# A change to a kernel

A Trainium2 kernel in raw Bass. Each change is traced through the code before it is run; then its result is given, and at the end why.

## The reference

~~~python
import numpy as np
import jax
import jax.numpy as jnp
def _softmax(x, axis=-1):
    return jax.nn.softmax(x, axis=axis)
def _gelu(x):
    return jax.nn.gelu(x, approximate=True)
def _silu(x):
    return jax.nn.silu(x)
def _sigmoid(x):
    return jax.nn.sigmoid(x)
def _layernorm(x, axis=-1, eps=1e-05):
    m = jnp.mean(x, axis=axis, keepdims=True)
    v = jnp.var(x, axis=axis, keepdims=True)
    return (x - m) / jnp.sqrt(v + eps)
def _scatter_add(tgt, idx, src, axis=0):
    return tgt.at[idx].add(src)
def _segment_sum(src, seg, n):
    return jax.ops.segment_sum(src, seg, n)
kernel_name = 'mk_adj_ffn_d1_adj_r2_43191f'
def setup_inputs(seed: int=0):
    np.random.seed(seed)
    _w = jnp.asarray
    def _rec_inputs():
        import jax
        import jax.numpy as jnp
        _gk = jax.random.key(seed)
        x = 7.22e-05 + 1 * jax.random.normal(jax.random.fold_in(_gk, 1), (2048, 256), jnp.float32)
        _a = jax.random.bernoulli(jax.random.fold_in(_gk, 2), 0.000976562, (2048, 2048))
        _a = jnp.logical_or(_a, jnp.eye(2048, dtype=bool))
        _af = _a.astype(jnp.float32)
        _af = _af * jax.random.uniform(jax.random.fold_in(_gk, 3), (2048, 2048), jnp.float32, 0.05, 1)
        adj = _af
        return (x, adj)
    x, adj = _rec_inputs()
    def _L0_gnn_setup():
        import jax, jax.numpy as jnp
        import numpy as np
        N = 8192
        F_IN = 256
        F_OUT = 256
        key = jax.random.key(seed)
        k = jax.random.split(key, 6)
        h = jax.random.normal(k[0], (N, F_IN), dtype=jnp.float32)
        adj = jax.random.uniform(k[1], (N, N), dtype=jnp.float32)
        W_neigh = jax.random.normal(k[2], (F_OUT, F_IN), dtype=jnp.float32) * (1.0 / np.sqrt(F_IN))
        b_neigh = jax.random.normal(k[3], (F_OUT,), dtype=jnp.float32) * 0.01
        W_self = jax.random.normal(k[4], (F_OUT, F_IN), dtype=jnp.float32) * (1.0 / np.sqrt(F_IN))
        b_self = jax.random.normal(k[5], (F_OUT,), dtype=jnp.float32) * 0.01
        return {'h': h, 'adj': adj, 'W_neigh': W_neigh, 'b_neigh': b_neigh, 'W_self': W_self, 'b_self': b_self}
    _L0_gnn_all = _L0_gnn_setup()
    _L0_gnn_in = {k: v for k, v in _L0_gnn_all.items() if k in ('W_neigh', 'b_neigh', 'W_self', 'b_self')}
    del _L0_gnn_all
    def _L0_ffn_setup():
        import jax, jax.numpy as jnp
        import numpy as np
        D_MODEL = 256
        N_EXPERTS = 8
        D_FF = 1024
        TOP_K = 2
        B, S = (2, 1024)
        key = jax.random.key(seed)
        ks = jax.random.split(key, 4)
        init = lambda k, shape, fan_in: jax.random.normal(k, shape, jnp.float32) / np.float32(np.sqrt(fan_in))
        return {'x': jax.random.normal(ks[0], (B, S, D_MODEL), jnp.float32), 'Wg': init(ks[1], (D_MODEL, N_EXPERTS), D_MODEL), 'bg': jnp.zeros((N_EXPERTS,), jnp.float32), 'W1': init(ks[2], (N_EXPERTS, D_MODEL, D_FF), D_MODEL), 'b1': jnp.zeros((N_EXPERTS, D_FF), jnp.float32), 'W2': init(ks[3], (N_EXPERTS, D_FF, D_MODEL), D_FF), 'b2': jnp.zeros((N_EXPERTS, D_MODEL), jnp.float32)}
    _L0_ffn_all = _L0_ffn_setup()
    _L0_ffn_in = {k: v for k, v in _L0_ffn_all.items() if k in ('Wg', 'bg', 'W1', 'b1', 'W2', 'b2')}
    del _L0_ffn_all
    return {'x': x, 'adj': adj, 'L0_gnn_W_neigh': _L0_gnn_in['W_neigh'], 'L0_gnn_b_neigh': _L0_gnn_in['b_neigh'], 'L0_gnn_W_self': _L0_gnn_in['W_self'], 'L0_gnn_b_self': _L0_gnn_in['b_self'], 'L0_ffn_Wg': _L0_ffn_in['Wg'], 'L0_ffn_bg': _L0_ffn_in['bg'], 'L0_ffn_W1': _L0_ffn_in['W1'], 'L0_ffn_b1': _L0_ffn_in['b1'], 'L0_ffn_W2': _L0_ffn_in['W2'], 'L0_ffn_b2': _L0_ffn_in['b2']}
def reference(x, adj, L0_gnn_W_neigh, L0_gnn_b_neigh, L0_gnn_W_self, L0_gnn_b_self, L0_ffn_Wg, L0_ffn_bg, L0_ffn_W1, L0_ffn_b1, L0_ffn_W2, L0_ffn_b2):
    import jax
    import jax.numpy as jnp
    def _L0_gnn_ref(h, adj, W_neigh, b_neigh, W_self, b_self):
        import jax, jax.numpy as jnp
        import numpy as np
        N = 8192
        F_IN = 256
        F_OUT = 256
        deg = jnp.sum(adj, axis=1, keepdims=True) + 1e-05
        adj_norm = adj / deg
        h_neigh = adj_norm @ h
        out = h_neigh @ W_neigh.T + b_neigh + h @ W_self.T + b_self
        return jax.nn.relu(out)
    def _L0_ffn_ref(x, Wg, bg, W1, b1, W2, b2):
        import jax, jax.numpy as jnp
        import numpy as np
        D_MODEL = 256
        N_EXPERTS = 8
        D_FF = 1024
        TOP_K = 2
        B, S = (2, 1024)
        b, s, d = x.shape
        xt = x.reshape(-1, d)
        logits = xt @ Wg + bg
        probs = jax.nn.softmax(logits, axis=-1)
        top_p, top_i = jax.lax.top_k(probs, TOP_K)
        top_p = top_p / top_p.sum(axis=-1, keepdims=True)
        T = xt.shape[0]
        combine = jnp.zeros((T, N_EXPERTS), x.dtype).at[jnp.arange(T)[:, None], top_i].add(top_p)
        h = jax.nn.relu(jnp.einsum('td,edf->etf', xt, W1) + b1[:, None, :])
        y = jnp.einsum('etf,efd->etd', h, W2) + b2[:, None, :]
        out = jnp.einsum('te,etd->td', combine, y)
        return out.reshape(b, s, d)
    x = x + _L0_gnn_ref(_layernorm(x, axis=-1), adj, L0_gnn_W_neigh, L0_gnn_b_neigh, L0_gnn_W_self, L0_gnn_b_self)
    x = x + _L0_ffn_ref(_layernorm(x, axis=-1)[None], L0_ffn_Wg, L0_ffn_bg, L0_ffn_W1, L0_ffn_b1, L0_ffn_W2, L0_ffn_b2)[0]
    return x
_drawn_inputs = setup_inputs
def setup_inputs(seed=0):
    import zlib
    import numpy as np
    out = dict(_drawn_inputs(seed))
    spreads = {'L0_ffn_bg': (0.0, 0.1), 'L0_ffn_b1': (0.0, 0.1), 'L0_ffn_b2': (0.0, 0.1)}
    factors = {'L0_gnn_b_neigh': 3.613, 'L0_gnn_b_self': 3.109}
    for name, (base, spread) in spreads.items():
        noise = np.random.default_rng([zlib.crc32(name.encode()), seed]).standard_normal(out[name].shape)
        drawn = base * np.exp(spread * noise) if base else spread * noise
        out[name] = jnp.asarray(drawn.astype(out[name].dtype))
    for name, factor in factors.items():
        out[name] = (out[name] * factor).astype(out[name].dtype)
    return out
~~~

## The kernel

This version passes the check below. Parts that the changes do not touch are left out, as marked.

~~~python
from contextlib import ExitStack
import concourse.bass as bass
from concourse import mybir
F32 = mybir.dt.float32
F32R = mybir.dt.float32r
BF16 = mybir.dt.bfloat16
I32 = mybir.dt.int32
U32 = mybir.dt.uint32
ALU = mybir.AluOpType
ACT = mybir.ActivationFunctionType
AX = mybir.AxisListType
Rows = bass.IndirectOffsetOnAxis
P = 128
EPS = 1e-5
TOPK = 2
SLOT = 2 * P
NOWHERE = float(1 << 20)
def gnn_moe_kernel(nc, x, adj_t, wn_t, ws_t, b_neigh, b_self, wg, bg, w12, b1_t, b2, out):
    N, D = x.shape
    E, F = b1_t.shape[0], b1_t.shape[1] * b1_t.shape[2]
    T = N // P
    DC = D // P
    FC = F // P
    G1 = D + 2
# ... lines 25 to 38 stand in the diff
            return ctx.enter_context(nc.sbuf_tensor(name, shape, dt))
        def sem(name):
            return ctx.enter_context(nc.semaphore(name))
        def sems(name, n=2):
            return [sem(f"{name}{j}") for j in range(n)]
        ident = sb("ident", [P, P])
        upper = sb("upper", [P, P], BF16)
# ... lines 46 to 52 stand in the diff
        bias_s = sb("bias_s", [P, D])
        bias = sb("bias", [P, D])
# ... lines 55 to 60 left out
        adj_raw = sb("adj_raw", [P, 2, N])
        split = sb("split", [P, max(4 * WW, T * (G1 + D) + 4 * N)], F32R)
# ... lines 63 to 65 left out
        zr = sb("zr", [P, RING, RW])
# ... lines 67 to 72 left out
        hot_pos = sb("hot_pos", [P, TOPK, E])
# ... lines 74 to 76 left out
        base0 = sb("base0", [P, E])
        eps = sb("eps", [P, 1])
        warm = sb("warm", [P, 2])
        slot_i = sb("slot_i", [P, RING, TOPK], I32)
        thr = sb("thr", [P, 8])
        tri = sb("tri", [P, E, E])
        iota_s = sb("iota_s", [P, NS])
        tb8 = sb("tb8", [P, 2, E, E])
        cnt = sb("cnt", [P, 3, E])
# ... lines 86 to 100 stand in the diff
        kept = sb("kept", [P, 2, 2], I32)
        zg = sb("zg", [P, 2, 2, RW])
        h_raw = sb("h_raw", [P, 2, 2 * SLOT])
        h_hi = sb("h_hi", [P, FC, SLOT], F32R)
        h_lo = sb("h_lo", [P, FC, SLOT], F32R)
        ex = sb("ex", [P, 2])
        num = sb("num", [P, 2])
        den = sb("den", [P, 2])
        coef = sb("coef", [P, 2, 2])
        y_b = sb("y_b", [P, 2 * D])
# ... lines 111 to 113 left out
        def adj_split(b, part):
            at = T * (G1 + D) + (2 * b + part) * N
            return split[:, at:at + N]
        def w_split(b, part):
            return split[:, (2 * b + part) * WW:(2 * b + part + 1) * WW]
        gw_raw = y_c[:].rearrange("p b j d -> p (b j d)").rearrange("p (c f) -> p c f", c=DC)
        gw_hi = h_hi[:, 0:FC // 2, :].rearrange("p a t -> p (a t)").rearrange("p (c f) -> p c f", c=DC)
        gw_lo = h_hi[:, FC // 2:FC, :].rearrange("p a t -> p (a t)").rearrange("p (c f) -> p c f", c=DC)
        bank = [ctx.enter_context(nc.psum_tensor(f"bank{j}", [P, 512], F32)) for j in range(8)]
        x_in = sems("x_in", 4)
        gw_in, bias_in = sem("gw_in"), sem("bias_in")
        consts = sem("consts")
        ones_ready = sem("ones_ready")
        dve_own = sem("dve_own")
# ... lines 128 to 144 left out
        fill_ready = sem("fill_ready")
        first_fill, fill_out = sem("first_fill"), sem("fill_out")
        past_ready = sem("past_ready")
        w_in, b_in, row_in = sems("w_in"), sems("b_in"), sems("row_in")
        w_hi_ready, w_lo_ready = sem("w_hi_ready"), sem("w_lo_ready")
        zt_ps, zt_hi_ready, zt_lo_ready = sem("zt_ps"), sem("zt_hi_ready"), sem("zt_lo_ready")
        hid_ps, hid_relu, hid_hi, hid_lo = sem("hid_ps"), sem("hid_relu"), sem("hid_hi"), sem("hid_lo")
        ex_ready, coef_step = sem("ex_ready"), sem("coef_step")
        y_ps, y_biased, y_ready = sem("y_ps"), sem("y_biased"), sem("y_ready")
        y_added = sems("y_added")
        kept_ready = sem("kept_ready")
        passed = {e: sem(f"passed_{e}") for e in ("sp", "pool", "dve")}
        NQ = FC // 2
        RELUS = [2 + 6 * (q // 2) + 4 * (q % 2) for q in range(NQ)]
        CHOICE = 4
# ... lines 160 to 168 stand in the diff
                x_v = x.rearrange("(t p) d -> p t d", p=P)
                for j in range(4):
                    sp.dma_start(x_sb[:, 4 * j:4 * j + 4, :], x_v[:, 4 * j:4 * j + 4, :]).then_inc(x_in[j], 16)
                sp.dma_start(gw_raw[:, :, 0:D], wn_t.rearrange("(c p) f -> p c f", p=P)).then_inc(gw_in, 16)
                sp.dma_start(gw_raw[:, :, D:2 * D], ws_t.rearrange("(c p) f -> p c f", p=P)).then_inc(gw_in, 16)
                sp.dma_start(bias_n[:], b_neigh[None, :].to_broadcast([P, D])).then_inc(bias_in, 16)
                sp.dma_start(bias_s[:], b_self[None, :].to_broadcast([P, D])).then_inc(bias_in, 16)
                sp.dma_start(wg_sb[:], wg.rearrange("(c p) e -> p c e", p=P)).then_inc(bias_in, 16)
                sp.dma_start(bg_sb[:], bg[None, :].to_broadcast([P, E])).then_inc(bias_in, 16)
                for b in range(2):
                    sp.dma_start(adj_raw[:, b, :], adj_t[b]).then_inc(adj_in[b], 16)
# ... lines 180 to 185 stand in the diff
                def store(i, b):
                    sp.wait_ge(z_ready, i + 1)
                    sp.dma_start(out[bass.ds(i * P, P), :], x1[:, b, :]).then_inc(x1_out[b], 16)
                with sp.Fori(0, T // 2 - 2) as k:
                    for b in range(2):
                        store(2 * k + b, b)
                        sp.wait_ge(adj_lo, 4 * k + 2 * b + 6)
                        sp.dma_start(adj_raw[:, b, :], adj_t[bass.ds(2 * k + b + 4, 1)].rearrange("a p n -> (a p) n")).then_inc(adj_in[b], 16)
                for i in range(T - 4, T):
# ... lines 195 to 249 stand in the diff
            def _(pool):
                pool.memset(ones[:], 1.0).then_inc(ones_ready, 1)
                pool.memset(ident[:], 0.0)
                pool.memset(upper[:], 1.0)
                pool.memset(zr[:], 0.0)
                pool.memset(zeros[:], 0.0)
# ... lines 256 to 262 stand in the diff
                pool.iota(base0[:], [[CAP, E]], base=0, channel_multiplier=0, allow_small_or_imprecise_dtypes=True)
# ... lines 264 to 277 stand in the diff
                    for c in range(TOPK):
                        pool.wait_ge(row_out[r][c], 16 * k)
                    pool.tensor_copy(zr[:, r, TOKEN:TOKEN + 1].bitcast(I32), tokens[:, bass.ds(i, 1)])
                    pool.tensor_copy(zr[:, r, FIRST:FIRST + 1], top_i[:, b, 0:1])
                    pool.tensor_tensor(zr[:, r, DROP:DROP + 1], top[:, b, 1:2], top[:, b, 0:1], ALU.subtract).then_inc(tail_ready, 1)
# ... lines 283 to 285 left out
                    for c in range(TOPK):
                        pool.indirect_dma_start(rows, Rows(slot_i[:, r, c:c + 1], 0), zr[:, r, :],
                                                None).then_inc(row_out[r][c], 16)
                with pool.Fori(0, T // RING) as k:
                    for r in range(RING):
# ... lines 291 to 302 stand in the diff
                    for j in range(2):
# ... lines 304 to 315 stand in the diff
                act.activation(warm[:, 0:1], ones[:, 0:1], ACT.Sqrt)
                act.wait_ge(gw_in, 32)
                act.activation(gw_hi[:], gw_raw[:], ACT.Copy).then_inc(gw_split, 1)
                act.wait_ge(var_all, 1)
                act.activation(ln[:, 1, :], ln[:, 0, :], ACT.Sqrt).then_inc(std_all, 1)
                def rows_high(i, b):
                    act.wait_ge(ht_ps, i + 1)
                    act.activation(zt[:, 2 * D * b:2 * D * b + D], bank[b][:, 0:D], ACT.Copy).then_inc(ht_hi, 1)
                def features_high(i, b):
                    act.wait_ge(gs_ps, i + 1)
                    act.activation(g_hi[:, bass.ds(i, 1), 0:D], bank[2 + b][:, None, 0:D], ACT.Copy).then_inc(g_hi_ready, 1)
                def high(i, b, half, k):
                    act.wait_ge(adj_in[b], 16 * k + 16)
                    cols = slice(half * HALF, half * HALF + HALF)
                    act.activation(adj_split(b, 0)[:, cols], adj_raw[:, b, cols], ACT.Copy).then_inc(adj_hi, 1)
# ... lines 331 to 339 left out
                def root(i):
                    act.wait_ge(var_ready, i + 1)
                    act.activation(sm[:, 4:5], mv[:, 0, 1:2], ACT.Sqrt, bias=eps[:]).then_inc(std_ready, 1)
                def logits_in(i):
                    act.wait_ge(zt_r_ps, i + 1)
                    act.activation(ztf[:], bank[6][:, 0:D], ACT.Copy).then_inc(zt_r_sb, 1)
# ... lines 346 to 354 left out
                with act.Fori(1, T // 2 - 1) as k:
# ... lines 356 to 362 left out
                for i in (T - 2, T - 1):
                    logits_in(i - 1)
# ... lines 365 to 405 stand in the diff
                    if not isinstance(s, int) or s >= 2:
                        act.wait_ge(y_added[0], 16 * s - 16)
                        act.wait_ge(y_added[1], 16 * s - 16)
# ... lines 409 to 426 stand in the diff
                def link(ins):
                    own[0] += 1
                    ins.then_inc(dve_own, 1)
                    dve.wait_ge(dve_own, own[0])
                for j in range(4):
                    dve.wait_ge(x_in[j], 16)
                    for t in range(4 * j, 4 * j + 4):
                        last = dve.bn_stats(stats[:, t, :], x_sb[:, t, :])
# ... lines 435 to 437 left out
                    link(last)
                for t in range(T - 4, T):
                    last = dve.bn_aggr(mv[:, t, :], stats[:, t, :])
                link(last)
                dve.tensor_scalar(ln[:, 0, :], mv[:, :, 1], EPS, None, ALU.add).then_inc(var_all, 1)
# ... lines 443 to 448 left out
                def normed(i, b):
                    dve.tensor_scalar(hn[:, b, None, :], x_sb[:, bass.ds(i, 1), :], mv[:, bass.ds(i, 1), 0], ln[:, 3, bass.ds(i, 1)],
                                      ALU.subtract, ALU.mult).then_inc(hn_ready, 1)
# ... lines 452 to 469 left out
                def low(i, b, half, k):
                    dve.wait_ge(adj_hi, 2 * i + half + 1)
                    cols = slice(half * HALF, half * HALF + HALF)
# ... lines 473 to 522 left out
                def turn(i, r, k4, choose=True, placed=True, lows=True):
# ... lines 524 to 572 left out
                    dve.scalar_tensor_tensor(out=sm[:, 8:9], in0=sm[:, 7:8], scalar=1.5, in1=sm[:, 5:6],
                                             op0=ALU.add, op1=ALU.mult).then_inc(dve_own, 1)
# ... lines 575 to 578 left out
                    dve.tensor_scalar(zr[:, r, 0:D], x1[:, b, :], mv[:, 0, 0:1], sm[:, 8:9], ALU.subtract,
                                      ALU.mult).then_inc(z_ready, 1)
# ... lines 581 to 594 left out
                def tlink(ins):
                    tn[0] += 1
# ... lines 597 to 653 stand in the diff
                        hi = h_hi[:, 2 * q:2 * q + 2, :].rearrange("p a t -> p (a t)")
                        if q % 2 == 0:
                            dve.tensor_copy(hi, raw).then_inc(hid_hi, 1)
# ... lines 657 to 683 stand in the diff
                def rows_t(i, b):
                    pe.wait_ge(hn_ready, i + 1)
                    if not isinstance(i, int) or i >= 2:
                        pe.wait_ge(ht_lo, i - 1)
                    for c in range(DC):
                        last = pe.transpose(bank[b][:, c * P:c * P + P], hn[:, b, c * P:c * P + P], ident[:])
                    last.then_inc(ht_ps, 1)
                def products(out_ap, terms):
                    for n, (o, w, m) in enumerate(terms):
                        last = pe.matmul(o, w, m, start=(n == 0), stop=(n == len(terms) - 1), skip_group_check=True)
                    return last
# ... lines 695 to 717 left out
                def aggregate(b, j0, j1):
                    hi, lo = adj_split(b, 0), adj_split(b, 1)
                    for j in range(j0, j1):
# ... lines 721 to 723 left out
                        last = pe.matmul(bank[b][:, 0:G1], lo[:, jj], g_hi[:, j, :], start=False, stop=(j == T - 1),
                                         skip_group_check=True)
                    return last
                def transpose_z(i, r):
# ... lines 728 to 730 left out
                    for c in range(DC):
                        last = pe.transpose(bank[6][:, c * P:c * P + P], zr[:, r, c * P:c * P + P], ident[:])
                    last.then_inc(zt_r_ps, 1)
                def logits(i):
# ... lines 735 to 737 left out
                    for c in range(DC):
                        last = pe.matmul(bank[7][:, 0:E], ztf[:, c * P:c * P + P], wg_sb[:, c, :], start=(c == 0), stop=(c == DC - 1))
# ... lines 740 to 768 left out
                with pe.Fori(1, T // RING) as k:
# ... lines 770 to 776 left out
                ranks(T - 2, 0)
                ranks(T - 1, 1)
# ... lines 779 to 797 stand in the diff
                        for c in range(2):
                            o = bank[2 + q][:, c * SLOT:c * SLOT + SLOT]
                            terms = []
                            for d in range(DC):
                                f = slice(d * F + (2 * q + c) * P, d * F + (2 * q + c) * P + P)
                                t = slice(d * SLOT, d * SLOT + SLOT)
# ... lines 804 to 832 stand in the diff
    import concourse.bacc as bacc
    from concourse.bass_utils import run_bass_kernel_spmd
    x, adj, w1, b1, w2, b2 = (np.asarray(a) for a in (x, adj, L0_ffn_W1, L0_ffn_b1, L0_ffn_W2, L0_ffn_b2))
# ... lines 836 to 859 left out
~~~

## The check

Each version is built for the chip and then run in the instruction-level simulator with its race detector on. The run must end, and the outputs must be finite and agree with the reference within bounds. A version can fail by a data race, a semaphore race, a deadlock, NaN or inf, wrong values, a read of memory that it has not written, or a refusal by the build. The simulator fills memory that was never written with NaN and refuses most reads of bytes that still belong to an earlier tile. The race detector takes semaphore waits and drains, with what follows from them, as order. Queue order serves between TensorE's matmuls and transposes, except in the row-tile case below; on another engine it does not order a compute instruction's write after an earlier compute instruction's read, whatever the distance. It also counts as data races, when nothing orders them, two engines on one PSUM bank and 32-partition quadrant, reads included; two matmuls from different row tiles of one tiling mode into one bank and quadrant; and two Pool instructions in which different Q7 cores both read or both write the same 16 partitions, the cores being counted from each operand's start partition. A wait on an engine's compute instruction covers its earlier compute instructions. Most reads of SBUF or PSUM bytes last written under another tensor's name are refused, padding included.

## Change 1, to the kernel above

~~~diff
--- before.py
+++ after.py
@@ -25,14 +25,16 @@
     HALF = N // 2
     WW = DC * F + FC * D
     WCH = WW // 4
-    SLOTS = (TOPK * N + E * SLOT - 1) // SLOT
-    TURNS = (SLOTS + 1) // 2
+    MAIN = 2 * SLOT
+    FIXED = E * (MAIN // SLOT)
+    OVER = max(min(e * ((N - MAIN + SLOT - 1) // SLOT), (TOPK * N - e * MAIN + e * (SLOT - 1)) // SLOT) for e in range(1, E + 1))
+    TURNS = (OVER + 1) // 2
     NS = 2 * TURNS + 2
     RING = 4
     RW = D + 4
     TOKEN, DROP, FIRST = D, D + 1, D + 2
     assert T % RING == 0 and T >= 3 * RING and DC == 2 and FC % 2 == 0 and WCH == F
-    CAP = N + SLOT
+    CAP = N + MAIN
     rows = nc.dram_tensor("rows", (E * CAP, RW), F32, kind="Internal").ap()
     with ExitStack() as ctx:
         def sb(name, shape, dt=F32):
@@ -46,7 +48,7 @@
         ones = sb("ones", [P, P], BF16)
         iota_e = sb("iota_e", [P, E])
         tokens = sb("tokens", [P, T], I32)
-        row_no = sb("row_no", [P, 2])
+        row_no = sb("row_no", [P, MAIN // P])
         wg_sb = sb("wg_sb", [P, DC, E])
         bg_sb = sb("bg_sb", [P, E])
         bias_n = sb("bias_n", [P, D])
@@ -86,15 +88,15 @@
         ends = sb("ends", [P, 2, E])
         ge = sb("ge", [P, 3, NS, E])
         tab_f = sb("tab_f", [P, 6, NS])
-        past = sb("past", [P, NS, 2], I32)
+        past = sb("past", [P, FIXED + NS, 2], I32)
         zeros = sb("zeros", [P, RW])
         fill_at = sb("fill_at", [1, E], I32)
-        past_f = sb("past_f", [P, NS, 2])
+        past_f = sb("past_f", [P, FIXED + NS, 2])
         tab = sb("tab", [P, 2, NS], I32)
         turn_slot = sb("turn_slot", [P, TURNS])
         used = sb("used", [P, TURNS])
-        last_f = sb("last_f", [P, 1])
-        last_turn = sb("last_turn", [P, 1], I32)
+        turns_f = sb("turns_f", [P, 1])
+        turns_i = sb("turns_i", [P, 1], I32)
         w_raw = sb("w_raw", [P, 2, WW])
         b1_sb = sb("b1_sb", [P, 2, FC])
         b2_sb = sb("b2_sb", [P, 2, D])
@@ -160,9 +162,9 @@
         LN2 = 8
         def settle(eng, name):
             eng.sem_inc(passed[name], 1)
-        def last_of(eng):
+        def turns_of(eng):
             eng.wait_ge(table_ready, 1)
-            return eng.value_load(last_turn[0:1, 0:1], min_val=0, max_val=TURNS - 1)
+            return eng.value_load(turns_i[0:1, 0:1], min_val=0, max_val=TURNS)
         with nc.Block() as block:
             @block.sync
             def _(sp):
@@ -180,6 +182,9 @@
                 sp.dma_start(w_raw[:, 0, :], w12[0]).then_inc(w_in[0], 16)
                 sp.dma_start(b1_sb[:, 0, :], b1_t[0]).then_inc(b_in[0], 16)
                 sp.dma_start(b2_sb[:, 0, :], b2[0:1, :].to_broadcast([P, D])).then_inc(b_in[0], 16)
+                sp.wait_ge(consts, 1)
+                sp.dma_start(rows[0:MAIN, :].rearrange("(j p) w -> p j w", p=P),
+                             zeros[:, None, :].to_broadcast([P, MAIN // P, RW])).then_inc(first_fill, 16)
                 for b in range(2):
                     sp.wait_ge(adj_lo, 2 * b + 2)
                     sp.dma_start(adj_raw[:, b, :], adj_t[2 + b]).then_inc(adj_in[b], 16)
@@ -195,55 +200,66 @@
                     store(i, i % 2)
                 def load_rows(b, at):
                     sp.dma_start(zg[:, b, :, :], rows[bass.ds(at, SLOT), :].rearrange("(j p) w -> p j w", p=P)).then_inc(row_in[b], 16)
-                def first_row(s):
-                    return sp.value_load(tab[0:1, 1, bass.ds(s, 1)], min_val=0, max_val=E * CAP - SLOT)
-                def fill_after(e, done):
-                    at = sp.value_load(fill_at[0:1, e:e + 1], min_val=0, max_val=E * CAP - SLOT)
-                    sp.dma_start(rows[bass.ds(at, SLOT), :].rearrange("(j p) w -> p j w", p=P),
-                                 zeros[:, None, :].to_broadcast([P, 2, RW])).then_inc(done, 16)
-                def expert(s):
-                    return sp.value_load(tab[0:1, 0, bass.ds(s, 1)], min_val=0, max_val=E - 1)
-                def load_weights(b, e):
-                    sp.dma_start(w_raw[:, b, :], w12[bass.ds(e, 1)].rearrange("a p n -> (a p) n")).then_inc(w_in[b], 16)
+                def fill_after(e):
+                    at = sp.value_load(fill_at[0:1, e:e + 1], min_val=0, max_val=E * CAP - MAIN)
+                    sp.dma_start(rows[bass.ds(at, MAIN), :].rearrange("(j p) w -> p j w", p=P),
+                                 zeros[:, None, :].to_broadcast([P, MAIN // P, RW])).then_inc(fill_out, 16)
+                def load_weights(v, e):
+                    sp.dma_start(w_raw[:, v, :], w12[bass.ds(e, 1)].rearrange("a p n -> (a p) n")).then_inc(w_in[v], 16)
+                def load_biases(v, e):
+                    sp.dma_start(b1_sb[:, v, :], b1_t[bass.ds(e, 1)].rearrange("a p n -> (a p) n")).then_inc(b_in[v], 16)
+                    sp.dma_start(b2_sb[:, v, :], b2[bass.ds(e, 1), :].to_broadcast([P, D])).then_inc(b_in[v], 16)
+                def first_row(u):
+                    return sp.value_load(tab[0:1, 1, bass.ds(u, 1)], min_val=0, max_val=E * CAP - SLOT)
+                def expert(u):
+                    return sp.value_load(tab[0:1, 0, bass.ds(u, 1)], min_val=0, max_val=E - 1)
                 def hold(s, value):
                     sp.wait_ge(s, value)
                     settle(sp, "sp")
-                def ahead(s, b):
-                    hold(w_lo_ready, 4 * s + 4)
-                    load_weights(b, expert(s + 2))
+                def rows_free(s):
                     hold(zt_ps, s + 1)
                     hold(kept_ready, s + 1)
                     hold(coef_step, 3 * s + 3)
-                    load_rows(b, first_row(s + 2))
-                    if not isinstance(s, int) or s >= 1:
-                        hold(y_biased, s)
-                    e = expert(s + 1)
-                    sp.dma_start(b1_sb[:, 1 - b, :], b1_t[bass.ds(e, 1)].rearrange("a p n -> (a p) n")).then_inc(b_in[1 - b], 16)
-                    sp.dma_start(b2_sb[:, 1 - b, :], b2[bass.ds(e, 1), :].to_broadcast([P, D])).then_inc(b_in[1 - b], 16)
-                sp.wait_ge(fill_ready, 1)
-                fill_after(0, first_fill)
+                load_weights(1, 1)
                 for r in range(RING):
                     for c in range(TOPK):
                         sp.wait_ge(row_out[r][c], 16 * T // RING)
                 sp.wait_ge(first_fill, 16)
-                load_rows(0, 0)
-                for e in range(1, E):
-                    fill_after(e, fill_out)
-                last = last_of(sp)
-                sp.wait_ge(fill_out, 16 * (E - 1))
-                load_rows(1, first_row(1))
-                load_weights(1, expert(1))
-                for s in range(2):
-                    ahead(s, s)
-                with sp.Fori(1, TURNS) as k:
-                    with sp.If(k < last + 1):
+                for h in range(2):
+                    load_rows(h, h * SLOT)
+                sp.wait_ge(fill_ready, 1)
+                for e in range(E):
+                    if e < E - 1:
+                        fill_after(e + 1)
+                    else:
+                        fill_after(0)
+                    hold(w_lo_ready, 4 * e + 4)
+                    if e == E - 2:
+                        turns = turns_of(sp)
+                    load_weights(e % 2, e + 2 if e + 2 < E else expert(e + 2 - E))
+                    if e > 0:
+                        hold(y_biased, 2 * e)
+                    load_biases((e + 1) % 2, e + 1 if e + 1 < E else expert(0))
+                    sp.wait_ge(fill_out, 16 * e + 16)
+                    for h in range(2):
+                        rows_free(2 * e + h)
+                        load_rows(h, (e + 1) * CAP + h * SLOT if e + 1 < E else first_row(h))
+                with sp.Fori(0, TURNS) as k:
+                    with sp.If(k < turns):
                         for b in range(2):
-                            ahead(2 * k + b, b)
+                            u = 2 * k + b
+                            hold(w_lo_ready, 4 * u + 4 * E + 4)
+                            load_weights(b, expert(u + 2))
+                            hold(y_biased, u + FIXED)
+                            load_biases(1 - b, expert(u + 1))
+                            rows_free(u + FIXED)
+                            load_rows(b, first_row(u + 2))
                 for j in range(2):
-                    hold(y_added[j], 32 * last + 32)
-                hold(b_in[0], 32 * last + 64)
-                hold(w_in[1], 16 * last + 32)
-                hold(row_in[1], 16 * last + 32)
+                    hold(y_added[j], 32 * turns + 16 * FIXED)
+                for b in range(2):
+                    hold(b_in[b], 32 * turns + 16 * (E + 2 - 2 * b))
+                    hold(w_in[b], 16 * turns + 8 * (E + 2))
+                    hold(row_in[b], 16 * turns + 8 * (FIXED + 2))
                 for j in range(2):
                     sp.wait_ge(x1_out[j], 16 * T // 2)
             @block.gpsimd
@@ -256,7 +272,7 @@
                 pool.memset(tri[:], 1.0)
                 pool.memset(g_hi[:, :, D:D + 1].bitcast(F32), 1.0)
                 pool.memset(g_hi[:, :, D + 1:D + 2].bitcast(F32), 0.0)
-                pool.iota(thr[:], [[SLOT, 8]], base=0, channel_multiplier=0, allow_small_or_imprecise_dtypes=True)
+                pool.iota(thr[:], [[SLOT, 8]], base=MAIN, channel_multiplier=0, allow_small_or_imprecise_dtypes=True)
                 pool.iota(iota_s[:], [[1, NS]], base=0, channel_multiplier=0, allow_small_or_imprecise_dtypes=True)
                 pool.iota(turn_slot[:], [[2, TURNS]], base=0, channel_multiplier=0, allow_small_or_imprecise_dtypes=True)
                 pool.iota(iota_e[:], [[1, E]], base=0, channel_multiplier=0, allow_small_or_imprecise_dtypes=True)
@@ -264,14 +280,14 @@
                 pool.iota(first_rows[:], [[CAP // P, E]], base=0, channel_multiplier=0, allow_small_or_imprecise_dtypes=True)
                 pool.memset(others[:], 1.0)
                 pool.memset(eps[:], EPS)
-                pool.iota(row_no[:], [[P, 2]], base=0, channel_multiplier=1, allow_small_or_imprecise_dtypes=True)
+                pool.iota(row_no[:], [[P, MAIN // P]], base=0, channel_multiplier=1, allow_small_or_imprecise_dtypes=True)
                 pool.iota(tokens[:], [[P, T]], base=0, channel_multiplier=1).then_inc(consts, 1)
                 pool.wait_ge(consts, 1)
                 pool.affine_select(ident[:], ident[:], [[-1, P]], ALU.not_equal, 1.0, base=0, channel_multiplier=1)
                 pool.affine_select(upper[:], upper[:], [[1, P]], ALU.is_gt, 0.0, base=0, channel_multiplier=-1)
                 pool.affine_select(others[:], others[:], [[-1, P]], ALU.is_ge, 0.0, base=0, channel_multiplier=1)
-                pool.affine_select(tri[:], tri[:], [[1, E], [-1, E]], ALU.is_ge, 0.0, base=0, channel_multiplier=0)
-                pool.memset(thr[:, 0:1], -1.0).then_inc(consts, 1)
+                pool.affine_select(tri[:], tri[:], [[1, E], [-1, E]], ALU.is_ge, 0.0, base=0,
+                                   channel_multiplier=0).then_inc(consts, 1)
                 def scatter(i, r, k):
                     b = r % 2
                     pool.wait_ge(mask_ready, i + 1)
@@ -291,12 +307,14 @@
                         scatter(RING * k + r, r, k)
                 for b in range(2):
                     pool.wait_ge(x1_out[b], 16 * T // 2)
-                def add(s, b, k):
-                    pool.wait_ge(row_in[b], 16 * k + 16)
+                def keep(s, b, n):
+                    pool.wait_ge(row_in[b], 16 * n)
                     pool.tensor_tensor(kept[:, b, None, :], zg[:, b, None, :, TOKEN].bitcast(I32), past[:, bass.ds(s, 1), :],
                                        ALU.add).then_inc(kept_ready, 1)
+                def add(s, b, n):
                     for j in range(2):
                         pool.wait_ge(y_added[j], 16 * s)
+                    keep(s + 1, 1 - b, n)
                     pool.wait_ge(kept_ready, s + 1)
                     pool.wait_ge(y_ready, 2 * s + 2)
                     settle(pool, "pool")
@@ -304,12 +322,15 @@
                         pool.indirect_dma_start(out, Rows(kept[:, b, j:j + 1], 0), y_c[:, b, j, :], None,
                                                 bounds_check=N - 1, oob_is_err=False,
                                                 compute_op=ALU.add).then_inc(y_added[j], 16)
-                last = last_of(pool)
                 pool.wait_ge(past_ready, 1)
+                keep(0, 0, 1)
+                for s in range(FIXED):
+                    add(s, s % 2, (s + 1) // 2 + 1)
+                turns = turns_of(pool)
                 with pool.Fori(0, TURNS) as k:
-                    with pool.If(k < last + 1):
+                    with pool.If(k < turns):
                         for b in range(2):
-                            add(2 * k + b, b, k)
+                            add(2 * k + b + FIXED, b, k + b + FIXED // 2 + 1)
             @block.scalar
             def _(act):
                 act.wait_ge(ones_ready, 1)
@@ -365,41 +386,37 @@
                     root(i)
                 logits_in(T - 1)
                 act.activation(warm[:, 1:2], ones[:, 0:1], ACT.Exp)
-                def high_w(b, c, k):
-                    act.wait_ge(w_in[b], 16 * k + 16)
+                def high_w(v, c, n):
+                    act.wait_ge(w_in[v], 16 * n)
                     cols = slice(c * WCH, c * WCH + WCH)
-                    act.activation(w_split(b, 0)[:, cols], w_raw[:, b, cols], ACT.Copy).then_inc(w_hi_ready, 1)
+                    act.activation(w_split(v, 0)[:, cols], w_raw[:, v, cols], ACT.Copy).then_inc(w_hi_ready, 1)
                 def high_z(s):
                     act.wait_ge(zt_ps, s + 1)
                     act.activation(zt[:, 0:2 * D], bank[6][:], ACT.Copy).then_inc(zt_hi_ready, 1)
-                def slot(s, b, k):
-                    act.wait_ge(row_in[b], 16 * k + 16)
+                def slot(s, b, v, rows_n, chunks, weights_n):
+                    act.wait_ge(row_in[b], 16 * rows_n)
                     if not isinstance(s, int) or s >= 1:
                         act.wait_ge(coef_step, 3 * s)
                     act.activation(ex[:], zg[:, b, :, DROP], ACT.Exp).then_inc(ex_ready, 1)
-                    act.wait_ge(b_in[b], 32 * k + 32)
+                    act.wait_ge(b_in[v], 32 * (weights_n - v))
                     if not isinstance(s, int) or s >= 1:
                         act.wait_ge(y_ps, s)
-                    if not isinstance(s, int) or s >= 1:
-                        high_w(1 - b, 0, k + b)
+                    high_w(1 - v, chunks[0], weights_n)
                     for q in range(NQ):
                         act.wait_ge(hid_ps, NQ * s + q + 1)
                         if not isinstance(s, int) or s > 0 or q >= 2:
                             act.wait_ge(hid_lo, NQ * s + q - 1)
                         for c in range(2):
                             act.activation(h_raw[:, q % 2, c * SLOT:c * SLOT + SLOT], bank[2 + q][:, c * SLOT:c * SLOT + SLOT],
-                                           ACT.Relu, bias=b1_sb[:, b, 2 * q + c:2 * q + c + 1]).then_inc(hid_relu, 1)
+                                           ACT.Relu, bias=b1_sb[:, v, 2 * q + c:2 * q + c + 1]).then_inc(hid_relu, 1)
                             if q % 2:
                                 act.activation(h_hi[:, 2 * q + c, :], bank[2 + q][:, c * SLOT:c * SLOT + SLOT],
-                                               ACT.Relu, bias=b1_sb[:, b, 2 * q + c:2 * q + c + 1]).then_inc(hid_relu, 1)
-                        if q == 0 and (not isinstance(s, int) or s >= 1):
+                                               ACT.Relu, bias=b1_sb[:, v, 2 * q + c:2 * q + c + 1]).then_inc(hid_relu, 1)
+                        if q == 1 and (not isinstance(s, int) or s >= 1):
                             results(s - 1, 1 - b)
-                    if isinstance(s, int) and s == 0:
-                        high_w(1 - b, 0, k + b)
-                    high_w(1 - b, 1, k + b)
                     high_z(s + 1)
-                    high_w(1 - b, 2, k + b)
-                    high_w(1 - b, 3, k + b)
+                    for c in chunks[1:]:
+                        high_w(1 - v, c, weights_n)
                 def results(s, b):
                     act.wait_ge(y_biased, s + 1)
                     act.wait_ge(coef_step, 3 * s + 3)
@@ -409,18 +426,23 @@
                     for j in range(2):
                         act.activation(y_c[:, b, j, :], y_b[:, j * D:j * D + D], ACT.Copy,
                                        scale=coef[:, b, j:j + 1]).then_inc(y_ready, 1)
+                def pair(k):
+                    for v in range(2):
+                        for h in range(2):
+                            slot(4 * k + 2 * v + h, h, v, 2 * k + v + 1, (2 * h, 2 * h + 1), k + v + 1)
                 act.wait_ge(acc_done, T)
                 for c in range(4):
-                    high_w(0, c, 0)
+                    high_w(0, c, 1)
                 high_z(0)
-                for s in range(2):
-                    slot(s, s, 0)
-                last = last_of(act)
-                with act.Fori(1, TURNS) as k:
-                    with act.If(k < last + 1):
+                pair(0)
+                with act.Fori(1, E // 2) as k:
+                    pair(k)
+                turns = turns_of(act)
+                with act.Fori(0, TURNS) as k:
+                    with act.If(k < turns):
                         for b in range(2):
-                            slot(2 * k + b, b, k)
-                results(2 * last + 1, 1)
+                            slot(2 * k + b + FIXED, b, b, k + FIXED // 2 + 1, (0, 1, 2, 3), k + b + E // 2 + 1)
+                results(2 * turns + FIXED - 1, 1)
             @block.vector
             def _(dve):
                 own = [0]
@@ -597,57 +619,60 @@
                     ins.then_inc(table_own, 1)
                     dve.wait_ge(table_own, tn[0])
                 dve.wait_ge(rank_ps, T + 1)
-                dve.tensor_copy(fill_at[:], bank[5][0:1, 0:E]).then_inc(fill_ready, 1)
-                tlink(dve.tensor_tensor(cnt[:, 0, :], bank[5][:, 0:E], base0[:], ALU.subtract))
+                tlink(dve.tensor_copy(ends[:, 0, :], bank[5][:, 0:E]))
+                dve.tensor_copy(fill_at[0:1, 1:E], ends[0:1, 0, 1:E])
+                dve.tensor_scalar(fill_at[0:1, 0:1], ends[0:1, 0, 0:1], float(MAIN), None, ALU.max).then_inc(fill_ready, 1)
+                tlink(dve.tensor_tensor(cnt[:, 0, :], ends[:, 0, :], base0[:], ALU.subtract))
                 tlink(dve.tensor_tensor(tb8[:, 0], cnt[:, 0, :, None].to_broadcast([P, E, E]), thr[:, None, :].to_broadcast([P, E, 8]), ALU.is_gt))
                 tlink(dve.tensor_reduce(cnt[:, 1, :], tb8[:, 0], AX.X, ALU.add))
                 tlink(dve.tensor_tensor(tb8[:, 1], tri[:], cnt[:, 1, None, :].to_broadcast([P, E, E]), ALU.mult))
                 tlink(dve.tensor_reduce(cnt[:, 2, :], tb8[:, 1], AX.X, ALU.add))
                 dve.tensor_tensor(used[:], turn_slot[:], cnt[:, 2, E - 1:E].to_broadcast([P, TURNS]), ALU.is_lt)
                 tlink(dve.tensor_tensor(ge[:, 0], iota_s[:, :, None].to_broadcast([P, NS, E]), cnt[:, 2, None, :].to_broadcast([P, NS, E]), ALU.is_ge))
-                dve.tensor_reduce(last_f[:], used[:], AX.X, ALU.add)
+                dve.tensor_reduce(turns_f[:], used[:], AX.X, ALU.add)
                 dve.tensor_reduce(tab_f[:, 0, :], ge[:, 0], AX.X, ALU.add)
                 tlink(dve.tensor_tensor(ge[:, 1], ge[:, 0], cnt[:, 1, None, :].to_broadcast([P, NS, E]), ALU.mult))
                 tlink(dve.tensor_reduce(tab_f[:, 1, :], ge[:, 1], AX.X, ALU.add))
                 tlink(dve.tensor_tensor(tab_f[:, 2, :], iota_s[:], tab_f[:, 1, :], ALU.subtract))
-                tlink(dve.tensor_scalar(tab_f[:, 2, :], tab_f[:, 2, :], float(SLOT), None, ALU.mult))
+                tlink(dve.tensor_scalar(tab_f[:, 2, :], tab_f[:, 2, :], float(SLOT), float(MAIN), ALU.mult, ALU.add))
                 tlink(dve.scalar_tensor_tensor(out=tab_f[:, 3, :], in0=tab_f[:, 0, :], scalar=float(CAP), in1=tab_f[:, 2, :],
                                                op0=ALU.mult, op1=ALU.add))
-                dve.tensor_scalar(last_turn[:], last_f[:], -1.0, None, ALU.add)
+                dve.tensor_copy(turns_i[:], turns_f[:])
                 dve.tensor_scalar(tab[:, 0, :], tab_f[:, 0, :], float(E - 1), None, ALU.min)
                 dve.scalar_tensor_tensor(out=tab[:, 1, :], in0=tab_f[:, 0, :], scalar=float(E), in1=tab_f[:, 3, :],
                                          op0=ALU.is_lt, op1=ALU.mult).then_inc(table_ready, 1)
-                dve.tensor_copy(ends[:, 0, :], bank[5][:, 0:E])
                 tlink(dve.memset(ends[:, 1, E - 1:E], -NOWHERE))
                 tlink(dve.tensor_tensor(ends[:, 1, 0:E - 1], ends[:, 0, 1:E], ends[:, 0, 0:E - 1], ALU.subtract))
                 tlink(dve.tensor_tensor(ge[:, 2], ge[:, 0], ends[:, 1, None, :].to_broadcast([P, NS, E]), ALU.mult))
                 tlink(dve.tensor_reduce(tab_f[:, 4, :], ge[:, 2], AX.X, ALU.add))
                 tlink(dve.scalar_tensor_tensor(out=tab_f[:, 5, :], in0=tab_f[:, 4, :], scalar=ends[:, 0, 0:1], in1=tab_f[:, 3, :],
                                                op0=ALU.add, op1=ALU.subtract))
-                tlink(dve.tensor_tensor(past_f[:], row_no[:, None, :].to_broadcast([P, NS, 2]),
+                dve.tensor_tensor(past_f[:, 0:FIXED, :].rearrange("p (e h) j -> p e (h j)", e=E),
+                                  row_no[:, None, :].to_broadcast([P, E, MAIN // P]),
+                                  cnt[:, 0, :, None].to_broadcast([P, E, MAIN // P]), ALU.is_ge)
+                tlink(dve.tensor_tensor(past_f[:, FIXED:FIXED + NS, :], row_no[:, None, 0:2].to_broadcast([P, NS, 2]),
                                         tab_f[:, 5, :, None].to_broadcast([P, NS, 2]), ALU.is_ge))
                 dve.tensor_scalar(past[:], past_f[:], NOWHERE, None, ALU.mult).then_inc(past_ready, 1)
-                def low_w(b, c, s):
-                    dve.wait_ge(w_hi_ready, 4 * s + c + 1)
+                def low_w(v, c, w):
+                    dve.wait_ge(w_hi_ready, 4 * w + c + 1)
                     cols = slice(c * WCH, c * WCH + WCH)
-                    dve.tensor_tensor(w_split(b, 1)[:, cols], w_raw[:, b, cols], w_split(b, 0)[:, cols],
+                    dve.tensor_tensor(w_split(v, 1)[:, cols], w_raw[:, v, cols], w_split(v, 0)[:, cols],
                                       ALU.subtract).then_inc(w_lo_ready, 1)
                 def low_z(s):
                     dve.wait_ge(zt_hi_ready, s + 1)
                     dve.tensor_tensor(zt[:, 2 * D:4 * D], bank[6][:], zt[:, 0:2 * D], ALU.subtract).then_inc(zt_lo_ready, 1)
-                def slot(s, b):
+                def slot(s, b, v, w, chunks, expert):
                     dve.wait_ge(ex_ready, s + 1)
                     if not isinstance(s, int) or s >= 2:
                         dve.wait_ge(y_ready, 2 * s - 2)
-                    dve.scalar_tensor_tensor(out=num[:], in0=zg[:, b, :, FIRST], scalar=tab_f[:, 0, bass.ds(s, 1)], in1=ex[:],
+                    dve.scalar_tensor_tensor(out=num[:], in0=zg[:, b, :, FIRST], scalar=expert, in1=ex[:],
                                              op0=ALU.is_equal, op1=ALU.max)
                     dve.tensor_scalar(den[:], ex[:], 1.0, None, ALU.add).then_inc(coef_step, 1)
                     dve.wait_ge(coef_step, 3 * s + 1)
                     dve.reciprocal(den[:], den[:]).then_inc(coef_step, 1)
                     dve.wait_ge(coef_step, 3 * s + 2)
                     dve.tensor_tensor(coef[:, b, :], den[:], num[:], ALU.mult).then_inc(coef_step, 1)
-                    if not isinstance(s, int) or s >= 1:
-                        low_w(1 - b, 0, s + 1)
+                    low_w(1 - v, chunks[0], w + 1)
                     for q in range(NQ):
                         dve.wait_ge(hid_relu, RELUS[-1] * s + RELUS[q])
                         raw = h_raw[:, q % 2, :]
@@ -657,27 +682,29 @@
                             dve.wait_ge(hid_hi, NQ // 2 * s + q // 2 + 1)
                         dve.tensor_tensor(h_lo[:, 2 * q:2 * q + 2, :].rearrange("p a t -> p (a t)"), raw, hi,
                                           ALU.subtract).then_inc(hid_lo, 1)
-                    if isinstance(s, int) and s == 0:
-                        low_w(1 - b, 0, s + 1)
-                    low_w(1 - b, 1, s + 1)
                     low_z(s + 1)
-                    low_w(1 - b, 2, s + 1)
-                    low_w(1 - b, 3, s + 1)
+                    for c in chunks[1:]:
+                        low_w(1 - v, c, w + 1)
                     dve.wait_ge(y_ps, s + 1)
                     if not isinstance(s, int) or s >= 1:
                         dve.wait_ge(y_ready, 2 * s)
                     dve.tensor_tensor(y_b[:].rearrange("p (j d) -> p j d", j=2), bank[b][:].rearrange("p (j d) -> p j d", j=2),
-                                      b2_sb[:, b, None, :].to_broadcast([P, 2, D]), ALU.add).then_inc(y_biased, 1)
+                                      b2_sb[:, v, None, :].to_broadcast([P, 2, D]), ALU.add).then_inc(y_biased, 1)
+                def pair(k):
+                    for v in range(2):
+                        for h in range(2):
+                            slot(4 * k + 2 * v + h, h, v, 2 * k + v, (2 * h, 2 * h + 1), iota_e[:, bass.ds(2 * k + v, 1)])
                 for c in range(4):
                     low_w(0, c, 0)
                 low_z(0)
-                for s in range(2):
-                    slot(s, s)
-                last = last_of(dve)
-                with dve.Fori(1, TURNS) as k:
-                    with dve.If(k < last + 1):
+                pair(0)
+                with dve.Fori(1, E // 2) as k:
+                    pair(k)
+                turns = turns_of(dve)
+                with dve.Fori(0, TURNS) as k:
+                    with dve.If(k < turns):
                         for b in range(2):
-                            slot(2 * k + b, b)
+                            slot(2 * k + b + FIXED, b, b, 2 * k + b + E, (0, 1, 2, 3), tab_f[:, 0, bass.ds(2 * k + b, 1)])
             @block.tensor
             def _(pe):
                 pe.wait_ge(consts, 2)
@@ -779,19 +806,19 @@
                 pe.wait_ge(hot_used, T)
                 pe.matmul(bank[5][:, 0:E], others[:], mask[:, 1, :], start=False, stop=True,
                           skip_group_check=True).then_inc(rank_ps, 1)
-                def transpose_slot(s, b, k):
-                    pe.wait_ge(row_in[b], 16 * k + 16)
+                def transpose_slot(s, b, n):
+                    pe.wait_ge(row_in[b], 16 * n)
                     if not isinstance(s, int) or s >= 1:
                         pe.wait_ge(zt_lo_ready, s)
                     for j in range(2):
                         for c in range(DC):
                             last = pe.transpose(bank[6][:, c * SLOT + j * P:c * SLOT + j * P + P], zg[:, b, j, c * P:c * P + P], ident[:])
                     last.then_inc(zt_ps, 1)
-                def slot(s, b, k):
-                    w_hi, w_lo = w_split(b, 0), w_split(b, 1)
+                def slot(s, b, v, w, next_rows):
+                    w_hi, w_lo = w_split(v, 0), w_split(v, 1)
                     z_hi, z_lo = zt[:, 0:2 * D], zt[:, 2 * D:4 * D]
                     pe.wait_ge(zt_lo_ready, s + 1)
-                    pe.wait_ge(w_lo_ready, 4 * s + 2)
+                    pe.wait_ge(w_lo_ready, 4 * w + 2)
                     for q in range(NQ):
                         if not isinstance(s, int) or s >= 1:
                             pe.wait_ge(hid_relu, RELUS[-1] * (s - 1) + RELUS[q])
@@ -804,29 +831,34 @@
                                 terms += [(o, w_hi[:, f], z_hi[:, t]), (o, w_hi[:, f], z_lo[:, t]), (o, w_lo[:, f], z_hi[:, t])]
                             last = products(o, terms)
                         last.then_inc(hid_ps, 1)
-                    transpose_slot(s + 1, 1 - b, k + b)
-                    pe.wait_ge(w_lo_ready, 4 * s + 4)
+                    transpose_slot(s + 1, 1 - b, next_rows)
+                    pe.wait_ge(w_lo_ready, 4 * w + 4)
                     if not isinstance(s, int) or s >= 2:
                         pe.wait_ge(y_biased, s - 1)
-                    for j in range(2):
-                        o = bank[b][:, j * D:j * D + D]
-                        t = slice(j * P, j * P + P)
-                        for c in range(FC):
-                            if j == 0 and c % 2 == 0:
-                                pe.wait_ge(hid_lo, NQ * s + c // 2 + 1)
-                            d = slice(DC * F + c * D, DC * F + c * D + D)
+                    for c in range(FC):
+                        if c % 2 == 0:
+                            pe.wait_ge(hid_lo, NQ * s + c // 2 + 1)
+                        d = slice(DC * F + c * D, DC * F + c * D + D)
+                        for j in range(2):
+                            o = bank[b][:, j * D:j * D + D]
+                            t = slice(j * P, j * P + P)
                             pe.matmul(o, h_hi[:, c, t], w_hi[:, d], start=(c == 0), stop=False, skip_group_check=True)
                             pe.matmul(o, h_hi[:, c, t], w_lo[:, d], start=False, stop=False, skip_group_check=True)
                             last = pe.matmul(o, h_lo[:, c, t], w_hi[:, d], start=False, stop=(c == FC - 1), skip_group_check=True)
                     last.then_inc(y_ps, 1)
-                transpose_slot(0, 0, 0)
-                for s in range(2):
-                    slot(s, s, 0)
-                last = last_of(pe)
-                with pe.Fori(1, TURNS) as k:
-                    with pe.If(k < last + 1):
+                def pair(k):
+                    for v in range(2):
+                        for h in range(2):
+                            slot(4 * k + 2 * v + h, h, v, 2 * k + v, 2 * k + v + h + 1)
+                transpose_slot(0, 0, 1)
+                pair(0)
+                with pe.Fori(1, E // 2) as k:
+                    pair(k)
+                turns = turns_of(pe)
+                with pe.Fori(0, TURNS) as k:
+                    with pe.If(k < turns):
                         for b in range(2):
-                            slot(2 * k + b, b, k)
+                            slot(2 * k + b + FIXED, b, b, 2 * k + b + E, k + b + FIXED // 2 + 1)
 def kernel(x, adj, L0_gnn_W_neigh, L0_gnn_b_neigh, L0_gnn_W_self, L0_gnn_b_self, L0_ffn_Wg, L0_ffn_bg,
            L0_ffn_W1, L0_ffn_b1, L0_ffn_W2, L0_ffn_b2):
     import numpy as np
~~~

### Trace

1. The diff, in order.
 - Constants: `MAIN = 512`, `FIXED = 16`, `OVER`, `TURNS`, `CAP = N + MAIN = 2560`. `row_no` becomes [P, 4]; `past` and `past_f` gain 16 entries; `turns_f`/`turns_i` replace `last_*`.
 - `turns_of` replaces `last_of`.
 - SP: an early zero fill of `rows[0:512]` on `first_fill`; a new expert loop with `fill_out`, `w_in`, `b_in`, `row_in`; a new overflow loop.
 - Pool: `thr` base; the second `consts` increment moves to `affine_select`; `keep`/`add`.
 - ACT: chunk order and parities, `results` at `q == 1`, `pair`.
 - DVE: `ends` copied first, `fill_at`, `thr` maths, `past_f` in two parts, `slot`, `pair`.
 - PE: `slot` by (v, w), and the second product's loops exchanged from j outside c to c outside j, in `bank[b]`.

2. Constants. With N=2048 and E=8, e experts over 512 rows give min(6e, (4096-512e+255e)//256). The values are 6, 12 and 13 for e=1, 2, 3 (3325//256=12 at e=3, 3582//256=13 at e=2, so min(12,13)=12), and 12 at e=3. `OVER`=12, so `TURNS`=6 and `NS`=14. The lookahead `first_row(u + 2)` reaches at most 13, inside NS.

3. `consts`. `zeros` is memset by Pool before the `iota` of `tokens` that increments `consts`, and SP holds on `consts` 1 before the fill reads `zeros`. The second increment now rides on the last `affine_select`, later than those of `ident`, `upper` and `others`. `pe.wait_ge(consts, 2)` is still met.

4. Is the early fill of `rows[0:512]` ordered before the scatters? The fill increments `first_fill`; the only printed wait is SP's own, after all the `row_out` waits. The scatter writes expert 0's rows, among them rows 0..511. Lines 283 to 285 of `scatter` are left out but unchanged. Before the change `first_fill` came only after SP had waited for every `row_out`, so an unchanged wait on it there would have deadlocked. Whether an order exists between the fill's writes and the scatters is not traced here. In time the fill runs well before the scatters, so its values survive. Whether the detector pairs the indirect destination row by row with a plain write is not shown. This stays open as a possible race.

5. Other fills. In iteration e, `fill_after(e + 1)` is issued and `fill_out >= 16e + 16` is waited for in the same iteration, so one increment of 16 is pending at a time. The rows lie past each expert's end. For expert 0, `max(end, 512)` protects the first region. The greatest start is 7·2560+2048=19968=E·CAP−MAIN, in range.

6. Weights. SP loads buffer 0 (expert 0) and buffer 1 (expert 1). In slot 0 ACT runs `high_w(1, 0, 1)`, needing `w_in[1]` 16: met. In slot 2 (v=1) it runs `high_w(0, 0, 2)`, needing 32 on `w_in[0]`. SP issues that load at e=0 after `w_lo_ready` 4, which the preamble gives. Overwriting `w_split(0)` in slot 2 follows `act.wait_ge(y_ps, 2)`, after both of expert 0's slots. PE's next expert waits for `w_lo_ready` 4w+2, then 4w+4. The order holds.

7. Biases. `b_in[v]` needs 32·(weights_n − v): 32 for v=0, k=0; 32 for v=1, k=0; 64 for v=0, k=1. SP's `load_biases(1, 1)` at e=0, and (0, 2) at e=1 after `y_biased` 2, supply these. At overflow slot k=0, b=0, weights_n is 5, giving 160: the initial one and the loads at e=1, 3, 5, 7 make five loads. Met.

8. Rows and Pool. Slot s needs `row_in[s%2]` at 16(s//2+1). Pool's `keep(s+1, 1-b, (s+1)//2+1)` follows that. For overflow s=16+2k+b the expression is k+b+9: k+9 for b=0, k+10 for b=1, equal to (s+1)//2+1. `kept[1-b]` is rewritten only after `y_added` reaches 16s, when slot s−1's DMA has landed.

9. Could DVE and ACT block each other? ACT in slot s calls `results(s-1)` at q=1 and needs `y_biased` s, given at the end of DVE's slot s−1. That add needed `y_ready` 2(s−1), given in ACT's slot s−1. DVE's q=1 work follows ACT's relus, which precede `results`. The last slot's `results(2 * turns + FIXED - 1, 1)` is outside the loop. No cycle appears. SP's `rows_free` needs slot 2e's `zt_ps`, `kept_ready` and `coef_step`, none of which needs the rows it then loads.

10. Table. `thr` holds 512, 768, up to 2304, so a count above 512 yields ceil((count−512)/256) extra slots. Offset 512 is added by the `float(MAIN)` second scalar. `past_f[:, 0:FIXED]` compares row 128m+p with the count; `row_no` covers m=0..3. `ends` is written under its own name before use.

11. PE's second product. D=256, so `o` for j=0 is columns 0..255 and for j=1 columns 256..511 of the one 2 KiB `bank[b]`, on the same 128 partitions. The order is now:
 - c=0, j=0: `start=True` clears the bank's bits, overwrites columns 0..255 and sets their bits; two further matmuls add.
 - c=0, j=1: `start=(c == 0)` is True again. The Trainium skill's PSUM page says a first matmul clears the written bits of the whole bank in the quadrants written, not the data. The bits of columns 0..255 are cleared too.
 - c=1, j=0: the first matmul has `start=False` and finds clear bits, so it overwrites. The three products of hidden chunk 0 are lost for j=0. The next two set-bit matmuls add.
 - c=1..7, j=1: bits are set, so sums are right.
 Formerly j=0's group closed at c=7 before j=1's start, so nothing was lost.

12. Does a line rescue it? `skip_group_check=True` only silences the check; no matmul re-adds chunk 0. DVE reads the whole bank once at `y_ps`. So 128 of the 256 rows in every slot miss 128 of 1024 hidden units. About an eighth of each affected expert sum is absent, finite but far beyond rounding, on every slot and every schedule.

13. Weighing. The lost partial sum in step 11 is certain under the written-bits rule and gives finite wrong outputs. If nothing orders the fill against the scatters in step 4, that race would be met earlier if the detector resolves indirect rows in DRAM; that is the main rival. Counts, tables and waits otherwise close, so a deadlock is unlikely. The forecast is wrong values.

Verdict before the run: it gives wrong values (chance of passing: 4 in 100).

### Result

The version gave wrong values.

~~~text
output 0 (2048, 256): relative error 9.758e-02 (under 2e-2 is asked for); farthest at (162, 208): -0.7343370318412781 for 0.28774410486221313
~~~

## Trying a fix

Step 11 found this fault. Output 0's finite relative error 9.758e-02, against the asked 2e-2, fits hidden chunk 0 lost for j=0. Both halves share `bank[b]`, so only its first matmul, at c=0 and j=0, may carry `start`; j=1 then overwrites where bits are clear.

~~~diff
--- before.py
+++ after.py
@@ -843,5 +843,5 @@
                             o = bank[b][:, j * D:j * D + D]
                             t = slice(j * P, j * P + P)
-                            pe.matmul(o, h_hi[:, c, t], w_hi[:, d], start=(c == 0), stop=False, skip_group_check=True)
+                            pe.matmul(o, h_hi[:, c, t], w_hi[:, d], start=(c == 0 and j == 0), stop=False, skip_group_check=True)
                             pe.matmul(o, h_hi[:, c, t], w_lo[:, d], start=False, stop=False, skip_group_check=True)
                             last = pe.matmul(o, h_lo[:, c, t], w_hi[:, d], start=False, stop=(c == FC - 1), skip_group_check=True)
~~~

The start at c=0, j=0 clears the whole bank's bits. The first j=1 matmul meets clear bits in its own columns and overwrites stale sums there; everything later adds. The loop order of the change stays, and no wait or space total changes. The remaining risk is a second fault in the table or fills that the lost chunk hid. Chance of passing: 93 in 100.

The patched version passed the check.

The run confirms the bit-clearing fault and its cure; it was made in the simulator, not on a chip. The patch adds no wait and gives up nothing of the change: the new loop order, the fixed slots and the shared `bank[b]` all stay. The pass also bears out the tables and fills under the checked inputs.

## Why change 1 failed

The deciding rule is in the PSUM page of the Trainium skill: a first matmul clears the written bits, not the data, of its whole 2 KiB bank in the quadrants it writes. Before the change, j=0 ended with c=7 before j=1 started, so no open group was cut. `skip_group_check=True` stood there too. The page reports the clearing as measured on trn2, with no error raised, so a chip would compute wrong sums too.

The trace in hindsight. The forecast was right. Step 11 decided it, and step 12's 128 of 1024 units for 128 rows of a slot recounts correctly.

Step 1 says that `past` and `past_f` gain 16 entries. That counts only `FIXED`: `NS` falls from 26 to 14, so both grow from 26 entries to 30.

Step 2 is false in "6, 12 and 13 for e=1, 2, 3": the values are 6, min(12, 13) = 12 and min(18, 12) = 12. `OVER` stays 12.

Step 4 is false in "came only after SP had waited for every `row_out`": the old code issued `fill_after(0, first_fill)` after `fill_ready` and before the `row_out` waits. The reason it gives for a deadlock falls. The step also leaned on left-out scatter lines and on a guess that the fill runs well before the scatters.

The patched version keeps that early fill and passed the check, so the detector reports no race there. That settles the doubt for the checker only.

To carry over. When a loop exchange interleaves matmul groups that were sequential, check whether two open groups share a PSUM bank and quadrant: the second group's `start=True` clears the first one's written bits even at disjoint columns.
